# A change to a kernel

A Trainium2 kernel in raw Bass. Each change is traced through the code before it is run; then its result is given, and at the end why.

## The inputs

From the reference program:

~~~python
kernel_name = 'mk_seq_preln_d1_jaxref_r4_5c19c4'
~~~

The reference program's inputs, by name, type and shape:

~~~text
L0_attn_x: float32 [16, 512, 512]
L0_attn_Wq: float32 [256, 512]
L0_attn_Wk: float32 [256, 512]
L0_attn_Wv: float32 [512, 512]
L0_attn_Wog: float32 [512, 512]
L0_attn_Wig: float32 [8, 512]
L0_attn_big: float32 [8]
L0_attn_Wfg: float32 [8, 512]
L0_attn_bfg: float32 [8]
L0_attn_gamma: float32 [8, 64]
L0_attn_Wout: float32 [512, 512]
L0_ffn_w1: float32 [2048, 512]
L0_ffn_b1: float32 [2048]
L0_ffn_w2: float32 [512, 2048]
L0_ffn_b2: float32 [512]
~~~

## The kernel

This version passes the check below. Parts that the changes do not touch are left out, as marked.

~~~python
from contextlib import ExitStack
import concourse.bass as bass
from concourse import mybir
F32 = mybir.dt.float32
F16 = mybir.dt.float16
I32 = mybir.dt.int32
ALU = mybir.AluOpType
ACT = mybir.ActivationFunctionType
AX = mybir.AxisListType
RMAX = bass.bass_isa.ReduceOp.max
RADD = bass.bass_isa.ReduceOp.add
P = 128
# ... lines 13 to 21 left out
def at(b, per, k):
    return b * per + k
# ... lines 24 to 32 left out
def block_program(nc, x, Wq, Wk, Wv, Wog, Wig, big, Wfg, bfg, gamma, Wout, w1, b1, w2, b2, out):
    B, S, D = x.shape
    QK, DV_ALL = Wq.shape[0], Wv.shape[0]
    NH, DHV = gamma.shape
# ... lines 37 to 68 left out
    with ExitStack() as ctx:
# ... lines 70 to 87 left out
        half = sb("half", [P, NH])
# ... lines 89 to 105 left out
        kT = sb("kT", [P, HG, S])
# ... lines 107 to 169 left out
        pa_fill, pf_fill, ps_fill, ph_fill = sem("pa_fill"), sem("pf_fill"), sem("ps_fill"), sem("ph_fill")
        pa_free = [sem("pa_free0"), sem("pa_free1")]
# ... lines 172 to 183 left out
        gate_dve, gate_act = sem("gate_dve"), sem("gate_act")
# ... lines 185 to 228 left out
        HALVES = (slice(0, T // 2), slice(T // 2, T))
# ... lines 230 to 239 left out
        USES_V, USE_GATE, USES_QK, USES_O, USES_OUT = range(4), 4, range(5, 9), range(9, 13), range(13, 17)
# ... lines 241 to 257 left out
        def _(sp):
# ... lines 259 to 284 left out
            def gate_rows(b):
                sp.wait_ge(r_ok, at(b, 1, 1))
                sp.dma_start(gate_r[b], th[0:NH, :]).then_inc(r_stored, 16)
                sp.wait_ge(gate_act, at(b, 5, 4))
# ... lines 289 to 320 left out
            def heads_out(b, fb):
                for j in range(T):
                    if fb is not None and j < T - 1:
# ... lines 324 to 327 left out
                    elif fb is not None:
# ... lines 329 to 332 left out
                if fb is not None:
# ... lines 334 to 360 left out
        def _(pool):
# ... lines 362 to 370 left out
            nc.gpsimd.memset(half[:, :], -0.5)
# ... lines 372 to 386 left out
            def layer_norm(b):
                pool.wait_ge(var1, at(b, 1, 1))
                nc.gpsimd.tensor_tensor(rstd[:, :], ve[:, :], half[:, 0:T], ALU.pow).then_inc(rstd1_ok, 1)
# ... lines 390 to 409 left out
            def head_norm(b, j):
                pool.wait_ge(hvar_ok, at(b, T, j + 1))
                nc.gpsimd.tensor_tensor(hinv[:, :], hvar[:, :], half[:, :], ALU.pow).then_inc(pool_a, 1)
# ... lines 413 to 425 left out
            def layer_norm2(b):
                pool.wait_ge(var2, at(b, 1, 1))
                nc.gpsimd.tensor_tensor(rstd[:, :], ve[:, :], half[:, 0:T], ALU.pow).then_inc(rstd2_ok, 1)
            layer_norm(0)
            def bounds(cols, sums, peaks, step):
# ... lines 431 to 438 left out
                nc.gpsimd.tensor_tensor(floor2[:, cols], bound[:, cols], half[:, 0:n], ALU.pow).then_inc(s_rbound, 1)
# ... lines 440 to 460 left out
            sequence(0, True)
            with pool.Fori(1, B - 1) as b:
                sequence(b, True)
            sequence(B - 1, False)
        @block.scalar
        def _(act):
            def sum_squares(g):
                if g == G_V:
                    act.wait_ge(s_const, 1)
                elif g is None:
                    act.wait_ge(s_sums, 1)
                else:
                    act.wait_ge(s_sums, 2)
                if g is None:
                    act.wait_ge(s_wload[4], 32)
                    nc.scalar.activation(sig[0:GROWS, 0, :], th, ACT.Square,
                                         accum_out=peak[0:GROWS, W_GATE:W_GATE + 1]).then_inc(s_sums, 1)
                else:
                    act.wait_ge(s_wload[g], 32 if g == G_QK else 16)
                    nc.scalar.activation(sig[:, :, :], group_rows(g), ACT.Square,
                                         accum_out=peak[:, W_V + g:W_V + g + 1]).then_inc(s_sums, 1)
            def weights_hi(*uses):
                for n in uses:
                    g, k = weight_use(n)
                    act.wait_ge(s_wfill, n + 1)
                    if n in (USES_V[0], USES_QK[0]):
                        act.wait_ge(s_scales, 1 if n == USES_V[0] else 2)
                    if g is None:
                        nc.scalar.activation(wgT[:, :, HI, 0:GROWS], wbank[n % 4][:, 0:KD * GROWS].rearrange("p (k r) -> p k r", r=GROWS),
                                             ACT.Copy, scale=wscale[:, W_GATE:W_GATE + 1]).then_inc(s_whi, 1)
                    else:
                        scale = gcol[:, k:k + 1] if g == G_OUT else wscale[:, W_V + g:W_V + g + 1]
                        nc.scalar.activation(wT[:, HI, k, g * D:(g + 1) * D], wbank[n % 4], ACT.Copy,
                                             scale=scale).then_inc(s_whi, 1)
            def replace_rows(g):
                act.wait_ge(s_wfill, (USES_V, USES_QK, USES_O)[g][-1] + 1)
                if g == G_O:
                    act.wait_ge(s_peak, 1)
                load_w1(act, g)
            def absolute_sums(w, done, *ns):
                for i, n in enumerate(ns):
                    act.wait_ge(s_w12[w][n // 2], 16)
                    if done + i > 0:
                        act.wait_ge(s_abs, done + i)
                    else:
                        act.wait_ge(gate_act, 5)
                    if w == 1 and n == 0:
                        act.wait_ge(s_asum, 1)
                    nc.scalar.activation(g32[:, :, :], rows[:, 2 * n:2 * n + 2, :], ACT.Abs,
                                         accum_out=asum[:, n:n + 1]).then_inc(s_abs, 1)
            def ternary_out(*pairs):
                for q in pairs:
                    act.wait_ge(s_ufill, q + 1)
                    nc.scalar.activation(w1T[:, :, 2 * q * P:(2 * q + 2) * P].rearrange("p k (u c) -> p u k c", c=P),
                                         pair_bank(q), ACT.Copy).then_inc(pf_free[q % 2], 1)
            def signs(*pairs):
                for q in pairs:
                    if q == 0:
                        act.wait_ge(s_thr, 2)
                    if q < 2:
                        act.wait_ge(s_ufill, UNITS // 2)
                    else:
                        act.wait_ge(s_ufill2, q - 1)
                    nc.scalar.activation(tern(2 * q), rows[:, 2 * q, :], ACT.Sign, bias=thr[:, 3:4])
                    nc.scalar.activation(low(2 * q), rows[:, 2 * q, :], ACT.Sign, bias=thr[:, 2:3]).then_inc(s_sign, 1)
            def ternary2_out(*pairs):
                for q in pairs:
                    act.wait_ge(s_ufill2, q + 1)
                    for u in (2 * q, 2 * q + 1):
                        nc.scalar.activation(w2T[:, 4 * (u % 4):4 * (u % 4) + 4, tok(u // 4)],
                                             pf[:, u % 2, :].rearrange("p (k c) -> p k c", c=P),
                                             ACT.Sign).then_inc(pf_free[u % 2], 1)
            def split_hi(b, ks):
                for k in ks:
                    n = x_index(b, k)
                    act.wait_ge(pa_fill, n + 1)
                    nc.scalar.activation(xT[:, HI, :, k, :], by_tile(pa[:, n % 2, :]), ACT.Copy, scale=X_SCALE).then_inc(x_hi, 1)
            def tokens_hi(b):
                act.wait_ge(xn_ok, at(b, T, T))
                nc.scalar.activation(parts1[:, HI, :, :], xin[:, :, :], ACT.Copy, scale=X_SCALE).then_inc(part1_hi, 1)
# ... lines 541 to 547 stand in the diff
                act.wait_ge(pa_fill, pa_filled(b, U_GATE))
                nc.scalar.activation(th, pa[P // 2:P // 2 + GROWS, U_GATE % 2, :], ACT.Copy).then_inc(gate_lo, 1)
                act.wait_ge(pa_free[U_GATE % 2], pa_done(b, U_GATE))
                nc.scalar.activation(th, th, ACT.Tanh, bias=gate_bias[:, 0:1],
                                     scale=evac[0:GROWS, W_GATE:W_GATE + 1]).then_inc(tanh_ok, 1)
                act.wait_ge(gate_dve, at(b, 4, 1))
                nc.scalar.activation(ge, ge, ACT.Exp).then_inc(gate_act, 1)
                value(b, 0)
                act.wait_ge(gate_dve, at(b, 4, 2))
                nc.scalar.activation(gl, gu, ACT.Ln).then_inc(gate_act, 1)
                between(*USES_QK[0:2])
                value(b, 1)
                between(USES_QK[2])
# ... lines 561 to 571 stand in the diff
                nc.scalar.activation(vaug[:, t, :, 0:DHV], pa[:, use % 2, :].rearrange("p (h v) -> p h v", v=DHV),
                                     ACT.Copy, scale=evac[:, W_V:W_V + 1]).then_inc(pa_free[use % 2], 1)
            def output_gate(b, *ns):
                for n in ns:
                    use = U_O + n
                    act.wait_ge(pa_fill, pa_filled(b, use))
                    nc.scalar.activation(sig[:, n, :], pa[:, use % 2, :], ACT.Copy,
                                         scale=evac[:, W_O:W_O + 1]).then_inc(pa_free[use % 2], 1)
            def sigmoids(b):
                for n in (U_O + 2, U_O + 3):
                    act.wait_ge(pa_free[n % 2], pa_done(b, n))
                nc.scalar.activation(sig[:, :, :], sig[:, :, :], ACT.Sigmoid).then_inc(sig_ok, 1)
            def gate_columns(b):
                act.wait_ge(ph_fill, at(b, PH_USES, U_GT + 1))
# ... lines 586 to 591 stand in the diff
                    nc.scalar.activation(kT[:, n, :], pa[:, use % 2, :], ACT.Copy,
                                         scale=evac[:, W_QK:W_QK + 1]).then_inc(pa_free[use % 2], 1)
            def queries(b, *ns):
                if 0 in ns:
                    act.wait_ge(r_stored, at(b, 16, 16))
                    act.wait_ge(w_stored, at(b, 16, 16))
                for n in ns:
                    use = U_Q + n
                    act.wait_ge(pa_fill, pa_filled(b, use))
                    nc.scalar.activation(qT[:, n, :], pa[:, use % 2, :], ACT.Copy,
                                         scale=evac[:, W_GELU:W_GELU + 1]).then_inc(pa_free[use % 2], 1)
            def decay(b, first):
                act.wait_ge(masked, at(b, NH // 2, first // 2 + 1))
                if first == 0:
                    act.wait_ge(ph_free, at(b, PH_USES, U_GT + 1))
                for h in (first, first + 1):
                    for j in range(T):
                        last = nc.scalar.activation(dec[:, h, tok(j)], dec[:, h, tok(j)], ACT.Exp,
                                                    bias=gtok[:, j, ROW_C, h:h + 1])
                    last.then_inc(d_ok, 1)
            def split2_hi(fb, ks):
                for k in ks:
                    act.wait_ge(pf_fill, pf_filled(fb, U_T2 + k))
                    nc.scalar.activation(x2T[:, HI, :, k, :], by_tile(pf[:, (U_T2 + k) % 2, :]), ACT.Copy,
                                         scale=X_SCALE).then_inc(x2t_hi, 1)
            def gelu(fb, f):
                use = U_F1 + f
                act.wait_ge(pf_fill, pf_filled(fb, use))
                if f >= 2:
                    act.wait_ge(gs_ok, at(fb, NF, f - 1))
                if f == 0:
                    act.wait_ge(gate_act, at(fb, 5, 5))
                nc.scalar.activation(g32[:, f % 2, :], pf[:, use % 2, :], ACT.Gelu, bias=b1c[:, f:f + 1],
                                     scale=1.0 / X_SCALE).then_inc(pf_free[use % 2], 1)
                act.wait_ge(pf_free[use % 2], pf_done(fb, use))
                nc.scalar.activation(gT[:, HI, f, :], g32[:, f % 2, :], ACT.Copy,
                                     scale=wscale[:, W_GELU:W_GELU + 1]).then_inc(g_hi, 1)
            def squares(b, j):
                act.wait_ge(ph_free, at(b, PH_USES, U_H + j + 1))
                nc.scalar.activation(square, cent[j % 2].rearrange("p (a s) -> p a s", a=2), ACT.Square).then_inc(sq_ok, 1)
            def gated_hi(b, j):
                act.wait_ge(gated_ok, at(b, T, j + 1))
                if j >= 2:
# ... lines 635 to 645 stand in the diff
                    if ahead:
                        tokens_hi(b + 1)
                    queries(b, 1)
                else:
                    weights_hi(*USES_O[0:2])
                    absolute_sums(0, 0, 6)
                    keys(b, 0)
                    replace_rows(G_QK)
                    weights_hi(*USES_O[2:4])
                    keys(b, 1)
                    replace_rows(G_O)
                    gate_columns(b)
                    absolute_sums(0, 1, 7, 0)
                    queries(b, 0)
                    absolute_sums(0, 3, 1)
                    queries(b, 1)
                    absolute_sums(0, 4, 2, 3, 4, 5)
                decay(b, 0)
                output_gate(b, 0)
                decay(b, 2)
                output_gate(b, 1)
                decay(b, 4)
                output_gate(b, 2)
                decay(b, 6)
                output_gate(b, 3)
                if run_f:
                    for f in range(NF):
                        gelu(fb, f)
                else:
                    ternary_out(*range(0, 5))
                    for n in range(3):
                        absolute_sums(1, UNITS // 2 + n, n)
                        ternary_out(5 + n)
                    absolute_sums(1, UNITS // 2 + 3, 3, 4, 5)
                    weights_hi(*USES_OUT)
                    absolute_sums(1, UNITS // 2 + 6, 6, 7)
                def between(make, use=()):
                    if not run_f:
                        signs(*make)
                        ternary2_out(*use)
                squares(b, 0)
                sigmoids(b)
                squares(b, 1)
                gated_hi(b, 0)
                between((0,))
                between((1,))
                squares(b, 2)
                between((), (0,))
                between((2,))
                gated_hi(b, 1)
                between((), (1,))
                squares(b, 3)
                between((3,), (2,))
                gated_hi(b, 2)
                between((4,), (3,))
                if not run_f:
                    split_hi(b + 1, (0, 1))
                between((5,), (4,))
                gated_hi(b, 3)
                between((6,), (5,))
                if not run_f:
                    split_hi(b + 1, (2, 3))
                between((7,), (6, 7))
            sum_squares(G_V)
            sum_squares(None)
            sum_squares(G_QK)
            split_hi(0, range(KD))
            weights_hi(*USES_V)
            weights_hi(USE_GATE)
            replace_rows(G_V)
            sequence(0, None, True)
            with act.Fori(1, B - 1) as b:
                sequence(b, b - 1, True)
            sequence(B - 1, B - 2, False)
            split2_hi(B - 1, range(KD))
            act.wait_ge(gs_ok, at(B - 1, NF, 0))
            for f in range(NF):
                gelu(B - 1, f)
        @block.vector
        def _(dve):
# ... lines 726 to 770 left out
            def weights_lo(*uses):
                for n in uses:
                    g, k = weight_use(n)
                    dve.wait_ge(s_whi, n + 1)
                    if g is None:
# ... lines 776 to 844 left out
            def tokens2_lo(fb, half, n):
                dve.wait_ge(part2_hi, at(fb, 2, n + 1))
                nc.vector.scalar_tensor_tensor(parts2[:, LO, half, :], xres[:, half, :], X_SCALE, parts2[:, HI, half, :],
                                               ALU.mult, ALU.subtract).then_inc(part2_ok, 1)
            def gate_decay(b, ch, between):
# ... lines 850 to 857 left out
                between[0]()
                dve.wait_ge(gate_act, at(b, 5, 1))
# ... lines 860 to 865 left out
                dve.wait_ge(gate_act, at(b, 5, 2))
# ... lines 867 to 886 left out
                between[1]()
# ... lines 888 to 1003 left out
            def gelu_lo(fb, f, after_parts=None):
                dve.wait_ge(g_hi, at(fb, NF, f + 1))
                if after_parts is not None and f == NF // 2:
# ... lines 1007 to 1015 left out
            def sequence(b, fb, ahead):
                ca = Chain(b, DVE_A)
                run_f = fb is not None
                gate_decay(b, ca, [lambda: norm2_apply(fb, (0, 1)) if run_f else None,
                                   lambda: norm2_apply(fb, (2, 3)) if run_f else weights_lo(*USES_QK)])
                if ahead:
                    norm_stats(b + 1)
                if run_f:
                    for n, half in enumerate(HALVES):
                        tokens2_lo(fb, half, n)
# ... lines 1026 to 1066 left out
                def between(q):
                    if not run_f:
                        ternary2(q)
# ... lines 1070 to 1075 left out
                between(0)
                between(1)
                done(1)
                head_stats(b, 2, ca)
                between(2)
                between(3)
                head_stats(b, 3, ca)
                done(2)
                between(4)
                gated(b, 3)
                between(5)
# ... lines 1087 to 1089 left out
                between(6)
                between(7)
# ... lines 1092 to 1120 left out
        def _(pe):
            PARTS = ((HI, HI), (HI, LO), (LO, HI))
            def weights(*uses):
                for n in uses:
# ... lines 1125 to 1128 left out
                    if g is None:
# ... lines 1130 to 1134 left out
                    for i in range(4):
                        if g is not None:
# ... lines 1137 to 1190 left out
            def gates(b):
                bank = take_pa(b, U_GATE)
                for k in range(KD):
                    nc.tensor.matmul(bank, wgT[:, k, :, :].rearrange("p a r -> p (a r)"), xT[:, HI, :, k, :],
                                     start=(k == 0), stop=False, skip_group_check=True)
                    last = nc.tensor.matmul(bank[0:P // 2, :], wgT[:, k, HI, :], xT[:, LO, :, k, :],
                                            start=False, stop=(k == KD - 1), skip_group_check=True)
                last.then_inc(pa_fill, 1)
# ... lines 1199 to 1212 left out
            def gate_columns(b):
                take_ph(b, U_GT)
                pe.wait_ge(gate_act, at(b, 5, 5))
# ... lines 1216 to 1306 left out
            def sequence(b, fb, ahead):
                def hidden(*fs):
                    if fb is not None:
                        for f in fs:
                            up(fb, f)
                def model(t, fs):
                    if fb is not None:
                        down(fb, t, fs)
                first = fb is None
# ... lines 1316 to 1320 left out
                gates(b)
                prepare(*USES_QK[0:2])
                if first:
                    weights_ready(*USES_V)
                for t in range(T):
                    tokens(b, U_V + t, xT[:, :, t, :, :], C_V)
                    prepare(*USES_QK[t + 2:t + 3])
                prepare(*USES_O[0:2])
                if first:
                    weights_ready(*USES_QK)
# ... lines 1331 to 1355 left out
                def between(q):
                    if first:
                        ternary2_transpose(q)
# ... lines 1359 to 1370 left out
                between(0)
                model(2, FIRST)
                between(1)
                chunk(b, 3)
                between(2)
                model(2, SECOND)
                between(3)
                project(b, 0)
                between(4)
# ... lines 1380 to 1385 left out
                between(5)
# ... lines 1387 to 1389 left out
                between(6)
# ... lines 1391 to 1395 left out
                between(7)
# ... lines 1397 to 1428 left out
~~~

## The check

Each version is built for the chip and then run in the instruction-level simulator with its race detector on. The run must end, and the outputs must be finite and agree with the reference within bounds. A version can fail by a data race, a semaphore race, a deadlock, NaN or inf, wrong values, a read of memory that it has not written, or a refusal by the build. The simulator fills memory that was never written with NaN and refuses most reads of bytes that still belong to an earlier tile. The race detector takes semaphore waits and drains, with what follows from them, as order. Queue order serves between TensorE's matmuls and transposes, except in the row-tile case below; on another engine it does not order a compute instruction's write after an earlier compute instruction's read, whatever the distance. It also counts as data races, when nothing orders them, two engines on one PSUM bank and 32-partition quadrant, reads included; two matmuls from different row tiles of one tiling mode into one bank and quadrant; and two Pool instructions in which different Q7 cores both read or both write the same 16 partitions, the cores being counted from each operand's start partition. A wait on an engine's compute instruction covers its earlier compute instructions. Most reads of SBUF or PSUM bytes last written under another tensor's name are refused, padding included.

## Change 1, to the kernel above

~~~diff
--- before.py
+++ after.py
@@ -541,7 +541,7 @@
             def tokens2_hi(fb, half):
                 act.wait_ge(xn2_ok, at(fb, T, half.stop))
                 nc.scalar.activation(parts2[:, HI, half, :], xres[:, half, :], ACT.Copy, scale=X_SCALE).then_inc(part2_hi, 1)
-            def gates(b):
+            def gates(b, fb):
                 def between(*uses):
                     if isinstance(b, int) and b == 0:
                         weights_hi(*uses)
@@ -561,11 +561,15 @@
                 value(b, 2)
                 act.wait_ge(gate_dve, at(b, 4, 3))
                 nc.scalar.activation(stack[32:32 + NH, :], gu, ACT.Exp, scale=-1.0).then_inc(gate_act, 1)
+                between(USES_QK[3])
+                value(b, 3)
+                if fb is not None:
+                    tokens2_hi(fb, HALVES[0])
                 act.wait_ge(gate_dve, at(b, 4, 4))
                 nc.scalar.activation(ge[:, 0:LATE], ge[:, 0:LATE], ACT.Exp).then_inc(gate_act, 1)
                 nc.scalar.activation(stack[64:64 + NH, 0:LATE], gf[:, 0:LATE], ACT.Exp).then_inc(gate_act, 1)
-                between(USES_QK[3])
-                value(b, 3)
+                if fb is not None:
+                    tokens2_hi(fb, HALVES[1])
             def value(b, t):
                 use = U_V + t
                 act.wait_ge(pa_fill, pa_filled(b, use))
@@ -586,6 +590,7 @@
                 nc.scalar.activation(gtok[:, :, :, :], ph[:, 0, :].rearrange("p (t a h) -> p t a h", t=T, h=32)[:, :, 0:3, 0:NH],
                                      ACT.Copy).then_inc(ph_free, 1)
             def keys(b, *ns):
+                act.wait_ge(gate_act, at(b, 5, 5))
                 for n in ns:
                     use = U_K + n
                     act.wait_ge(pa_fill, pa_filled(b, use))
@@ -635,11 +640,9 @@
                     act.wait_ge(hoT_loaded[j - 2], at(b, 16, 16))
                 nc.scalar.activation(head_parts[j % 2][:, HI, :], cent[j % 2], ACT.Copy).then_inc(ho_hi, 1)
             def sequence(b, fb, ahead):
-                gates(b)
+                gates(b, fb)
                 run_f = fb is not None
                 if run_f:
-                    for half in HALVES:
-                        tokens2_hi(fb, half)
                     keys(b, 0, 1)
                     gate_columns(b)
                     queries(b, 0)
~~~

### Trace

1. Hunks in order.
- `gates(b)` becomes `gates(b, fb)`; the only call shown is changed with it.
- In `gates`, `between(USES_QK[3])` and `value(b, 3)` move ahead of `gate_dve` 4. `tokens2_hi` for half 0 goes before that wait, half 1 after the two late Exps. Touched, among others: `wT`, `vaug`, `parts2`, `pa`, `s_whi`, `pa_free`, `part2_hi`.
- `keys` gains `act.wait_ge(gate_act, at(b, 5, 5))`.
- `sequence` drops the `tokens2_hi` loop after `gates`.

2. Counts. `gate_act` still rises five times per block, in the order ge, gl, stack 32, ge late, stack 64. For b=0 the new wait asks 5, for b=1 it asks 10, for the last block 5(B-1)+5. All five are issued on ACT before `keys`, so the wait is reachable. The printed increments are all ACT's, so no other engine's increment meets it early.

3. Does half 0 wait for something that needs ACT further on? `xn2_ok` must reach 4fb+2. DVE runs `norm2_apply(fb, (0, 1))` in `between[0]()`, before `dve.wait_ge(gate_act, at(b, 5, 1))`. ACT has issued gate_act 1 to 3 by then. No cycle.

4. Does half 1? It needs 4fb+4, from `norm2_apply(fb, (2, 3))` in `between[1]()`. ACT has passed `gate_dve` 4 and both Exps. The DVE's printed wait on the result, `part2_hi` in `tokens2_lo`, follows `gate_decay`. Even if hidden code after `between[1]` waits for gate_act 5, ACT issues that before half 1. No cycle.

5. Can `value(b, 3)` stall before `gate_dve` 4? PE issues tokens V0, prepare QK[2], V1, prepare QK[3], V2, V3. `value(b, 2)` already precedes, so PE has passed prepare QK[3]. V3 takes the bank last used by V1, which ACT has freed. `gates` on PE already reads all tokens of `xT`, HI and LO, so V3 awaits no fresh split. In block 0, `weights_hi(8)` waits `s_wfill` 9, met by that same prepare. Nothing shown leads back to `gate_dve` 4.

6. Block 0 on DVE: `between[1]` is `weights_lo(*USES_QK)`, waiting `s_whi` up to 9. In the passing code ACT raised 9 only after `gate_dve` 4, so that increment must precede `between[1]`. Raising 9 earlier only helps.

7. What ordering did the old position give? Then, `pa_free` from `value(b, 3)`, `s_whi` 9 and `part2_hi` 2fb+1 all covered the two late Exps. Now the first two do not, and half 0's `part2_hi` does not either. Who used this?
- `kT`: if gate rows share its bytes, `keys` writes after an Exp's read on ACT, which queue order does not order for the detector. The new wait closes this whatever the layout.
- PE reading `stack`: `pe.wait_ge(gate_act, at(b, 5, 5))` is explicit.
- SP's row store: `gate_act` 4 is explicit.
- `g32`: `absolute_sums` waits 5 in block 0. In later blocks `gelu` waits only for fb's five, but `keys` has already waited for b's on the same engine.
- `queries`, `output_gate`, `decay`: after `keys` on ACT, so covered.
- DVE: `tokens2_lo` of half 1 still covers both Exps. The half 0 LO write touches only `parts2`. In block 0, `weights_lo` on O uses would need `s_whi` 10 or more, raised after the Exps.

8. Could `parts2` share bytes with `ge`, `gf` or `stack`, so that an earlier half 0 destroys an input? In the old order `tokens2_hi` followed the Exps with only V3's `pa_fill` and `xn2_ok` between; neither covers those Exps' reads by anything printed, so sharing would already have been flagged. The allocation lines are left out, leaving a small residue.

9. Earlier readers of `parts2` (PE on block fb-1): half 0 still comes after `value(b, 3)`'s `pa_fill`, the same PE progress as before. `vaug` tile 3 is likewise written only after V3's fill. Both write-after-read orders are kept.

10. New operands: none; the moved ACTIVATEs keep their operands. `fb` None skips both calls, as the old `run_f` did. Each half is issued once, 0 then 1, so `part2_hi` still reaches 2fb+1 and 2fb+2 for `tokens2_lo`. Values are unchanged.

11. Weighing: no fault is found. The riskiest access is the `kT` write after Exps that `value(b, 3)` no longer covers; `act.wait_ge(gate_act, at(b, 5, 5))` closes it. Hidden DVE and SP lines leaning on the lost cover are the remaining doubt. A pass is expected.

Verdict before the run: it passes the check (chance of passing: 83 in 100).

### Result

The version passed the check.

## Why change 1 passed

A near version failed with a data race:

~~~text
RaceCondition: Single-core race (core 0)
WRITE(kT) without proper synchronization with prior op READ(kT) which is Activation instruction #160, but this WRITE is only synchronized with Activation instructions through #157.
Prior Instruction I-886 : ACT Activation out=[dt.float32@stack_set+32768:[[512, 8], [1, 384]]] in=[dt.float32@kT_set+512:[[1024, 8], [1, 384]], 0, 1, 0] func=ActivationFunctionType.Exp  update:S[gate_act]++1
[cut]
~~~

From that version to this one:

~~~diff
--- before.py
+++ after.py
@@ -591,4 +591,5 @@
                                      ACT.Copy).then_inc(ph_free, 1)
             def keys(b, *ns):
+                act.wait_ge(gate_act, at(b, 5, 5))
                 for n in ns:
                     use = U_K + n
~~~

The risky place is `kT`. The near version's message shows that a late gate row lives in its bytes: instruction I-886, the Exp whose output goes to `stack_set` and which raises `gate_act`, reads `kT_set+512` over 8 partitions and 384 columns. That shape fits `stack[64:64 + NH, 0:LATE]` from `gf[:, 0:LATE]`, the last of the five increments. `keys` then writes `kT[:, n, :]` on the same engine.

By the check's rule, queue order on ScalarE does not order a write after an earlier read. Before the change, `value(b, 3)` and both `tokens2_hi` calls stood between the Exps and `keys`, with semaphore increments behind the Exps; likely a wait that follows from one of them, such as the `pa_fill` wait in `keys`, covered the read. After the move, `value(b, 3)` and the first half stand before the Exps, and the message says the write was synchronized only through Activation #157, while the read is #160.

The one added line, `act.wait_ge(gate_act, at(b, 5, 5))`, waits for the fifth increment of block b, which the reading Exp itself raises. It is reachable, since all five are issued earlier on ACT, and it covers that Exp and the ACT compute instructions issued before that Exp. The rule comes from the check and the message. What the chip would do without the wait is not run.

The trace in hindsight. Step 7 decided it: it asked what the old position had ordered, allowed that gate rows might share `kT`, and closed that with the new wait. The message confirms the sharing. Step 8 infers disjoint `parts2` bytes from the passing code because the allocation lines are left out; steps 4, 5 and 6 also lean on unseen DVE and PE lines. The pass settles the doubt about hidden readers for this check.

To carry over. When ScalarE instructions move ahead of others whose completion later waits used to cover, find each later ScalarE write that may alias the moved-past reads, and check that an explicit drain, or a wait from which the completion of those reads follows (such as one on a semaphore raised by the last of them or by a later ScalarE compute instruction), stands between.
